# Random-feature linear attention and Sinkhorn-routed top-2 expert layer

A Trainium2 kernel in raw Bass, and a series of changes to it. Each change is traced through the code, then its result is given.

The kernel normalises NT = 32 token tiles, runs linear attention over NB = 16 batches of two tiles, and adds a top-2 expert layer whose routing comes from Sinkhorn iterations. Each engine has its own program in one block, ordered only by semaphores: `attend_early` runs the batches before `EARLY`, the expert phase follows, and `attend_late` finishes the remaining batches. Pool scatters rows of `xn` into `slots_x` in DRAM by the indices in `slot_i`, two scatters per tile; SP loads the slot tiles, the other engines compute the experts, and SP stores `slots_y`. Pool then gathers two rows per token into `y_back`, a ring of `RING` = 8 slots, and VectorE's `combine` adds them, weighted, into `acc` in NG = 8 groups of four tiles. SP stores each group of `acc` once both its expert rows and its attention projections are added.

## The inputs

The reference program's inputs, by name, type and shape:

~~~text
L0_attn_x: float32 [16, 256, 128]
L0_attn_w_qkv: float32 [128, 384]
L0_attn_w_out: float32 [128, 128]
L0_attn_b_out: float32 [128]
L0_attn_proj: float32 [16, 8, 32]
L0_ffn_router_w: float32 [8, 128]
L0_ffn_router_b: float32 [8]
L0_ffn_temperature: float32 [1]
L0_ffn_wg: float32 [8, 128, 256]
L0_ffn_wp: float32 [8, 128, 256]
L0_ffn_wo: float32 [8, 256, 128]
~~~

## The kernel

This version passes the check below. Parts that the changes do not touch are left out, as marked.

~~~python
from contextlib import ExitStack
import concourse.bass as bass
from concourse import mybir
F32 = mybir.dt.float32
F32R = mybir.dt.float32r
I32 = mybir.dt.int32
ALU = mybir.AluOpType
ACT = mybir.ActivationFunctionType
AX_X = mybir.AxisListType.X
P = 128
LN_EPS = 1e-5
DEN_EPS = 1e-6
GATE_EPS = 1e-8
SINKHORN_ITERS = 3
SQRT_TABLE = "sqrt_and_others"
EXP_LN_TABLE = "natural_log_exp_and_others"
def build_program(nc, x, wqT, wkT, wv, w_out, b_out, proj, router_wT, router_b, temperature, w_expert, out):
    D = wv.shape[0]
    NT = x.shape[1] // D
    NB = NT // 2
    HEADS, F = 16, proj.shape[1]
    HD = D // HEADS
    E = router_wT.shape[1]
    FF = w_expert.shape[2] // 3
    FC = FF // P
    FEAT = HEADS * F
    CH = FEAT // P
    HC = HEADS // CH
    VC = HC * HD
    AUG = VC + HC
    TOPK = 2
    ST = 256
    SLOT_TILES = (NT * P * TOPK - E) // ST + E
    LOOP = 6
    GROUP = 4
    NG = NT // GROUP
    RING = 8
    BY_ACT = 2
    LOOP_FROM = 2
    LINKS = 8
    LAST_LINKS = 3
    EARLY = 8
    slots_x = nc.dram_tensor("slots_x", [SLOT_TILES * ST, D], F32, kind="Internal").ap()
    slots_y = nc.dram_tensor("slots_y", [SLOT_TILES * ST, D], F32, kind="Internal").ap()
    with ExitStack() as ctx:
        def sb(name, shape, dt=F32):
            return ctx.enter_context(nc.sbuf_tensor(name, shape, dt))
        def sem(name):
            return ctx.enter_context(nc.semaphore(name))
        ident = sb("ident", [P, P])
        ones = sb("ones", [P, P])
        earlier = sb("earlier", [P, P])
        head_of_row = sb("head_of_row", [P, HEADS])
        chunk_mask = sb("chunk_mask", [P, AUG])
        rank_of_expert = sb("rank_of_expert", [P, E])
        tile_number = sb("tile_number", [P, SLOT_TILES, E])
        scan_keep = sb("scan_keep", [P, E, NT])
        eps_tile = sb("eps_tile", [P, 1])
        zeros = sb("zeros", [P, 2 * D])
        acc = sb("acc", [P, NT, D])
        xn = sb("xn", [P, NT, D])
        xnT = sb("xnT", [P, NT * P])
        wqT_sb, wkT_sb, wv_sb, w_out_sb = (sb(n, [P, D]) for n in ("wqT_sb", "wkT_sb", "wv_sb", "w_out_sb"))
        b_out_sb = sb("b_out_sb", [P, D])
        proj_sb = sb("proj_sb", [P, F])
        proj_diag = sb("proj_diag", [P, HEADS, F])
        w_feat = sb("w_feat", [P, 2, FEAT])
        router_sb = sb("router_sb", [P, E])
        router_b_sb = sb("router_b_sb", [P, E])
# ... lines 70 to 88 left out
        W = NT * E
# ... lines 90 to 95 left out
        gate_sum, gate_inv, best_rank = (sb(n, [P, NT]) for n in ("gate_sum", "gate_inv", "best_rank"))
        top = [sb(f"top{k}", [P, NT]) for k in range(TOPK)]
        chosen = [sb(f"chosen{k}", [P, W]) for k in range(TOPK)]
        is_best, ranked, mask = (sb(n, [P, W]) for n in ("is_best", "ranked", "mask"))
        top_sum, top_inv = sb("top_sum", [P, NT]), sb("top_inv", [P, NT])
        weight = [sb(f"weight{k}", [P, NT]) for k in range(TOPK)]
        totals, prefix, start = (sb(n, [P, E, NT]) for n in ("totals", "prefix", "start"))
        position, picked = sb("position", [P, W]), [sb(f"picked{k}", [P, W]) for k in range(TOPK)]
        padded_i, tiles_i = sb("padded_i", [P, E], I32), sb("tiles_i", [P, E], I32)
        tiles_f, tiles_end, first_slot = (sb(n, [P, E]) for n in ("tiles_f", "tiles_end", "first_slot"))
        slot_f = [sb(f"slot_f{k}", [P, NT]) for k in range(TOPK)]
        slot_i = [sb(f"slot_i{k}", [P, NT], I32) for k in range(TOPK)]
        past = sb("past", [P, SLOT_TILES, E])
        expert_f = sb("expert_f", [P, SLOT_TILES])
# ... lines 110 to 118 left out
        y_tile = [sb(f"y_tile{i}", [P, 2, D]) for i in range(2)]
        y_back = sb("y_back", [P, RING, TOPK, D])
        bank = [ctx.enter_context(nc.psum_tensor(f"bank{i}", [P, 512], F32)) for i in range(8)]
        V_BANK, Z_BANK, QT_BANK, KV_BANK, ROUTE_BANK = 0, 1, 5, 6, 7
        ND = CH * AUG
        x_landed = [sem(f"x_landed{g}") for g in range(NG)]
        feature_weights_landed, weights_landed, zeros_landed = (
            sem(n) for n in ("feature_weights_landed", "weights_landed", "zeros_landed"))
        zeros_set, consts_set, ident_set, chunk_mask_set = (
            sem(n) for n in ("zeros_set", "consts_set", "ident_set", "chunk_mask_set"))
        stats_done, moments_done, std_done, rstd_done, shift_done = (
            sem(n) for n in ("stats_done", "moments_done", "std_done", "rstd_done", "shift_done"))
        xn_by_dve, xn_by_act = sem("xn_by_dve"), sem("xn_by_act")
        xnT_ready, xnT_copied, scores_ready, base_added = (
            sem(n) for n in ("xnT_ready", "xnT_copied", "scores_ready", "base_added"))
        diag_ready, w_feat_ready, w_feat_copied = sem("diag_ready"), sem("w_feat_ready"), sem("w_feat_copied")
        xT_staged = [sem(f"xT_staged{i}") for i in range(2)]
        z_ready, z_negmax, z_shifted, feat_ready = (
            sem(n) for n in ("z_ready", "z_negmax", "z_shifted", "feat_ready"))
        v_ready, v_copied, kv_ready, kv_masked = (sem(n) for n in ("v_ready", "v_copied", "kv_ready", "kv_masked"))
        qT_ready, qT_copied, nd_ready, den_step, att_ready = (
            sem(n) for n in ("qT_ready", "qT_copied", "nd_ready", "den_step", "att_ready"))
        attT_ready, attT_copied, proj_ready, acc_added = (
            sem(n) for n in ("attT_ready", "attT_copied", "proj_ready", "acc_added"))
        route_step = sem("route_step")
        row_shifted, row_exped, row_summed, row_lned, row_normed = (
            sem(n) for n in ("row_shifted", "row_exped", "row_summed", "row_lned", "row_normed"))
        cols_in, col_maxed, col_summed, col_lned, col_normed, rows_in = (
            sem(n) for n in ("cols_in", "col_maxed", "col_summed", "col_lned", "col_normed", "rows_in"))
        gates_exped, mask_ready, counts_ready, slots_ready, experts_ready = (
            sem(n) for n in ("gates_exped", "mask_ready", "counts_ready", "slots_ready", "experts_ready"))
        scattered = sem("scattered")
        w_landed = [sem(f"w_landed{i}") for i in range(LOOP)]
        rows_landed = [sem(f"rows_landed{i}") for i in range(2)]
        y_stored = [sem(f"y_stored{i}") for i in range(2)]
        w_high_ready, w_low_ready, xT_high_ready, xT_low_ready = (
            sem(n) for n in ("w_high_ready", "w_low_ready", "xT_high_ready", "xT_low_ready"))
        xT_ready, up_ready, relu_done, hidden_ready, y_ready, y_copied = (
            sem(n) for n in ("xT_ready", "up_ready", "relu_done", "hidden_ready", "y_ready", "y_copied"))
        gathered = [sem(f"gathered{i}") for i in range(RING)]
        row_added = [sem(f"row{k}_added") for k in range(TOPK)]
        out_stored = sem("out_stored")
        N_FEATURE_WEIGHTS, N_WEIGHTS = 4, 5
        def routing_tile(j):
            return (j % 2) * NB + j // 2
        def by_tile(t):
            return t[:, :].rearrange("p (i e) -> p i e", e=E)
        def wide(t, n):
            return t[:, :].unsqueeze(2).broadcast_to([P, t.shape[1], n])
        def over_tiles(t, n):
            return t[:, :].unsqueeze(1).broadcast_to([P, n, t.shape[1]])
        def qT_bank(h, route):
            return QT_BANK if h == 0 or route else ROUTE_BANK
        def late(v, n):
            return not isinstance(v, int) or v >= n
        def attend_early(engine, step):
            step(-1, -1, 1, back=False, tail=False, route=True)
            step(0, 0, 0, tail=False, route=True)
            for b in range(1, LOOP_FROM):
                step(b, b // 2, b % 2)
            with engine.Fori(LOOP_FROM // 2, EARLY // 2) as i:
                step(2 * i, i, 0)
                step(2 * i + 1, i, 1)
        def attend_late(step):
            for b in range(EARLY, NB + 1):
                step(b, b // 2, b % 2, front=b + 1 < NB, back=b < NB)
        def ahead(n, q, r):
            return LOOP * q + r + n, q + (r + n) // LOOP, (r + n) % LOOP
        def before(q, r):
            return LOOP // 2 * q + r // 2
        def exists(k):
            return not isinstance(k, int) or k < SLOT_TILES
        def experts(engine, step):
            for k in range(LOOP):
                step(k // LOOP, k % LOOP)
            last = (SLOT_TILES - LOOP + 1) // LOOP
            with engine.Fori(1, last) as q:
                for r in range(LOOP):
                    step(q, r)
            for k in range(LOOP * last, SLOT_TILES):
                step(k // LOOP, k % LOOP)
        block = ctx.enter_context(nc.Block())
        @block.sync
        def _(sp):
            for g in range(NG):
                cols = slice(g * GROUP * D, (g + 1) * GROUP * D)
                sp.dma_start(acc[:, g * GROUP:(g + 1) * GROUP, :].rearrange("p j d -> p (j d)"),
                             x[:, cols]).then_inc(x_landed[g], 16)
            for dst, src in ((wv_sb[:, :], wv), (w_out_sb[:, :], w_out), (b_out_sb[:, :], b_out.broadcast_to([P, D])),
                             (router_b_sb[:, :], router_b.broadcast_to([P, E])),
                             (temp_sb[:, :], temperature.broadcast_to([P, 1]))):
                sp.dma_start(dst, src).then_inc(weights_landed, 16)
            sp.wait_ge(zeros_set, 1)
            ZR = ST * SLOT_TILES // P
            for r in range(0, ZR, 2):
                rows = slots_x.rearrange("(p r) d -> p (r d)", p=P)
                sp.dma_start(rows[:, r * D:(r + 2) * D], zeros[:, :]).then_inc(zeros_landed, 16)
            def stage(f_half, par):
                f = 2 * f_half + par
                sp.wait_ge(z_ready, 4 * (f - 1))
                sp.wait_ge(v_ready, f - 1)
                cols = bass.ds(f * (2 * P), 2 * P)
                sp.dma_start(xT_stage[par][:, :], xnT[:, cols]).then_inc(xT_staged[par], 16)
            sp.wait_ge(xnT_copied, NG)
            with sp.Fori(LOOP_FROM // 2, EARLY // 2) as i:
                stage(i, 1)
                stage(i + 1, 0)
            expert_reg = sp.alloc_register("expert_reg")
            ys = slots_y.rearrange("(k t p) d -> k p t d", t=2, p=P)
            xs = slots_x.rearrange("(k t p) d -> k p t d", t=2, p=P)
            def load_rows(k, q, r):
                if late(k, 2):
                    sp.wait_ge(xT_ready, k - 1)
                sp.dma_start(x_tile[r % 2][:, :, :],
                             xs[bass.ds(k, 1), :, :, :].rearrange("a p t d -> (a p) t d"))\
                    .then_inc(rows_landed[r % 2], 16)
            def load_weights(k, q, r):
                sp.reg_load(expert_reg, expert_i[0:1, bass.ds(k, 1)])
                e = bass.ds(sp.snap(expert_reg, min_val=0, max_val=E - 1), 1)
                if late(k, LOOP):
                    sp.wait_ge(y_ready, k - LOOP + 1)
                sp.dma_start(w_tile[r][:, :], w_expert[e, :, :].rearrange("a p n -> (a p) n"))\
                    .then_inc(w_landed[r], 16)
            def store_tile(k, q, r):
                sp.wait_ge(y_copied, k + 1)
                sp.dma_start(ys[bass.ds(k, 1), :, :, :].rearrange("a p t d -> (a p) t d"),
                             y_tile[r % 2][:, :, :]).then_inc(y_stored[r % 2], 16)
            def expert_step(q, r):
                weights, rows = ahead(LOOP - 1, q, r), ahead(4, q, r)
                if exists(weights[0]) and late(weights[0], LOOP):
                    load_weights(*weights)
                if exists(rows[0]):
                    load_rows(*rows)
                store_tile(*ahead(0, q, r))
            sp.wait_ge(experts_ready, 1)
            for k in range(LOOP):
                load_weights(*ahead(k, 0, 0))
            sp.wait_ge(scattered, 16 * NT * TOPK)
            for k in range(4):
                load_rows(*ahead(k, 0, 0))
            experts(sp, expert_step)
            for g in range(NG):
                sp.wait_ge(row_added[TOPK - 1], GROUP * (g + 1))
                sp.wait_ge(acc_added, GROUP // 2 * (g + 1))
                cols = slice(g * GROUP * D, (g + 1) * GROUP * D)
                sp.dma_start(out[:, cols], acc[:, g * GROUP:(g + 1) * GROUP, :].rearrange("p j d -> p (j d)"))\
                    .then_inc(out_stored, 16)
            sp.wait_ge(out_stored, 16 * NG)
        @block.gpsimd
        def _(pool):
            pool.memset(zeros[:, :], 0.0).then_inc(zeros_set, 1)
            pool.memset(ident[:, :], 0.0).then_inc(zeros_set, 1)
            pool.memset(eps_tile[:, :], LN_EPS).then_inc(consts_set, 1)
            pool.memset(ones[:, :], 1.0).then_inc(consts_set, 1)
            pool.memset(head_of_row[:, :], 1.0).then_inc(zeros_set, 1)
            pool.memset(earlier[:, :], 1.0).then_inc(zeros_set, 1)
            pool.memset(scan_keep[:, :, :], 1.0).then_inc(zeros_set, 1)
            for i in range(2):
                pool.memset(v_aug[i][:, :, :, VC:AUG], 1.0).then_inc(consts_set, 1)
            pool.wait_ge(zeros_set, 5)
            pool.affine_select(out=ident[:, :], in_=ident[:, :], compare_op=ALU.not_equal, fill=1.0, base=0,
                               pattern=[[-1, P]], channel_multiplier=1).then_inc(ident_set, 1)
            pool.affine_select(out=head_of_row[:, :], in_=head_of_row[:, :], compare_op=ALU.is_ge, fill=0.0, base=0,
                               pattern=[[-HD, HEADS]], channel_multiplier=1).then_inc(zeros_set, 1)
            pool.affine_select(out=earlier[:, :], in_=earlier[:, :], compare_op=ALU.is_ge, fill=0.0, base=-1,
                               pattern=[[1, P]], channel_multiplier=-1).then_inc(consts_set, 1)
            pool.wait_ge(zeros_set, 6)
            pool.affine_select(out=head_of_row[:, :], in_=head_of_row[:, :], compare_op=ALU.is_ge, fill=0.0,
                               base=HD - 1, pattern=[[HD, HEADS]], channel_multiplier=-1).then_inc(ident_set, 1)
            pool.memset(scan_keep[:, :, 0:1], 0.0).then_inc(consts_set, 1)
            pool.iota(rank_of_expert[:, :], pattern=[[-1, E]], base=E, channel_multiplier=0,
                      allow_small_or_imprecise_dtypes=True).then_inc(consts_set, 1)
            pool.iota(tile_number[:, :, :], pattern=[[1, SLOT_TILES], [0, E]], base=0, channel_multiplier=0,
                      allow_small_or_imprecise_dtypes=True).then_inc(consts_set, 1)
            pool.wait_ge(weights_landed, 16 * N_WEIGHTS)
            for g in range(NG):
                tiles = acc[:, g * GROUP:(g + 1) * GROUP, :]
                pool.wait_ge(xn_by_dve, g + 1)
                pool.wait_ge(xn_by_act, g + 1)
                pool.tensor_tensor(tiles, tiles, xn[:, g * GROUP:(g + 1) * GROUP, :], ALU.add)\
                    .then_inc(base_added, 1)
                pool.wait_ge(base_added, 2 * g + 1)
                pool.tensor_tensor(tiles, tiles, over_tiles(b_out_sb, GROUP), ALU.add).then_inc(base_added, 1)
            pool.wait_ge(zeros_landed, 16 * (ST * SLOT_TILES // P // 2))
            for k in range(TOPK):
                pool.wait_ge(slots_ready, k + 1)
                for j in range(NT):
                    i = routing_tile(j)
                    pool.indirect_dma_start(slots_x, bass.IndirectOffsetOnAxis(slot_i[k][:, i:i + 1], 0),
                                            xn[:, j, :], None).then_inc(scattered, 16)
            def weights_low(k, q, r):
                pool.wait_ge(w_high_ready, k + 1)
                pool.tensor_tensor(w_low[r % 2][:, :], w_tile[r][:, 0:2 * FF], w_high[r % 2][:, :].bitcast(F32),
                                   ALU.subtract).then_inc(w_low_ready, 1)
            experts(pool, lambda q, r: weights_low(*ahead(0, q, r)))
            pool.wait_ge(y_stored[0], 16 * ((SLOT_TILES + 1) // 2))
            pool.wait_ge(y_stored[1], 16 * (SLOT_TILES // 2))
            for j in range(NT):
                i = routing_tile(j)
                if j >= RING:
                    pool.wait_ge(row_added[1], j - RING + 1)
                for k in range(TOPK):
                    pool.indirect_dma_start(y_back[:, j % RING, k, :], None, slots_y,
                                            bass.IndirectOffsetOnAxis(slot_i[k][:, i:i + 1], 0))\
                        .then_inc(gathered[j % RING], 16)
            for r in range(RING):
                pool.wait_ge(gathered[r], 16 * TOPK * (NT // RING))
        CONSTS = 8
        @block.tensor
        def _(pe):
            def feature_weights():
                pe.wait_ge(diag_ready, 1)
                diag = proj_diag[:, :, :].rearrange("p h f -> p (h f)")
                pe.matmul(bank[2][:, :], wkT_sb[:, :], diag, start=True, stop=True).then_inc(w_feat_ready, 1)
                pe.matmul(bank[3][:, :], wqT_sb[:, :], diag, start=True, stop=True).then_inc(w_feat_ready, 1)
            def keep_warm(n, free_bank):
                for _ in range(n):
                    pe.matmul(bank[free_bank][:, 0:P], ones[:, :], ones[:, :], start=True, stop=True)
            def transposes(g):
                if g >= 2:
                    pe.wait_ge(xnT_copied, g - 1)
                pe.wait_ge(xn_by_dve, g + 1)
                pe.wait_ge(xn_by_act, g + 1)
                for t in range(GROUP):
                    mm = pe.transpose(bank[g % 2][:, t * P:(t + 1) * P], xn[:, g * GROUP + t, :], ident[:, :])
                mm.then_inc(xnT_ready, 1)
            def router(g):
                pe.wait_ge(xnT_copied, g + 1)
                for t in range(GROUP):
                    j = g * GROUP + t
                    i = routing_tile(j)
                    mm = pe.matmul(bank[ROUTE_BANK][:, i * E:(i + 1) * E], xnT[:, j * P:(j + 1) * P],
                                   router_sb[:, :], start=True, stop=True)
                mm.then_inc(scores_ready, 1)
# ... lines 353 to 363 left out
            def xT(f, par, half):
                if isinstance(f, int):
                    return xnT[:, (2 * f + half) * P:(2 * f + half + 1) * P]
                return xT_stage[par][:, half * P:(half + 1) * P]
            def z(n, f, f_half, par):
                if n == 0 and not isinstance(f, int):
                    pe.wait_ge(xT_staged[par], 16 * (f_half + par - LOOP_FROM // 2))
                if late(f, 1):
                    pe.wait_ge(z_shifted, 4 * f + n - 3)
                pe.matmul(bank[Z_BANK + n][:, :], xT(f, par, n % 2), w_feat[:, n // 2, :],
                          start=True, stop=True).then_inc(z_ready, 1)
            def v(f, par):
                if late(f, 1):
                    pe.wait_ge(v_copied, f)
                for h in range(2):
                    mm = pe.matmul(bank[V_BANK][:, h * P:(h + 1) * P], xT(f, par, h),
                                   wv_sb[:, :], start=True, stop=True)
                mm.then_inc(v_ready, 1)
            def kv(b, par):
                pe.wait_ge(feat_ready, 4 * b + 2)
                pe.wait_ge(v_copied, b + 1)
                if late(b, 1):
                    pe.wait_ge(att_ready, b)
                if isinstance(b, int) and b == EARLY:
                    pe.wait_ge(y_copied, SLOT_TILES)
                for c in range(CH):
# ... lines 390 to 393 left out
            def qT(h, b, par, route):
# ... lines 395 to 397 left out
                elif h == 1:
                    pe.wait_ge(slots_ready, TOPK)
                    pe.wait_ge(qT_copied, 2 * b)
                elif late(b, 2):
# ... lines 402 to 406 left out
            def numden(b, par):
                pe.wait_ge(qT_copied, 2 * b + 2)
                pe.wait_ge(kv_masked, b + 1)
                for h in range(2):
                    for c in range(CH):
                        at = ND + (h * CH + c) * AUG
                        mm = pe.matmul(bank[KV_BANK][:, at:at + AUG], qT_sb[h][:, c * P:(c + 1) * P],
                                       kv_sb[par][:, c, :], start=True, stop=True)
                mm.then_inc(nd_ready, 1)
            def attention_T(b):
                pe.wait_ge(att_ready, b + 1)
                for h in range(2):
                    mm = pe.transpose(bank[V_BANK][:, (2 + h) * P:(3 + h) * P], att[:, h * P:(h + 1) * P],
                                      ident[:, :])
                mm.then_inc(attT_ready, 1)
            def project(b, last, route):
                pe.wait_ge(attT_copied, b + 1)
                if not last:
                    pe.wait_ge(qT_copied, 2 * b + (4 if route else 3))
                for h in range(2):
                    mm = pe.matmul(bank[QT_BANK][:, h * P:(h + 1) * P], attT[:, h * P:(h + 1) * P],
                                   w_out_sb[:, :], start=True, stop=True)
                mm.then_inc(proj_ready, 1)
# ... lines 430 to 451 left out
            def step(b, b_half, par, front=True, back=True, tail=True, route=False):
                f, f_half, f_par = b + 1, b_half + par, 1 - par
                link = LINKS * f if route else None
                if front:
                    z(0, f, f_half, f_par)
# ... lines 457 to 498 left out
            def rows_T(k, q, r):
                pe.wait_ge(rows_landed[r % 2], 16 * (before(q, r) + 1))
                if late(k, 2):
                    pe.wait_ge(xT_low_ready, k - 1)
                for t in range(2):
                    mm = pe.transpose(bank[r % 2][:, t * P:(t + 1) * P], x_tile[r % 2][:, t, :], ident[:, :])
                mm.then_inc(xT_ready, 1)
# ... lines 506 to 529 left out
            def expert_step(q, r):
                if exists(ahead(2, q, r)[0]):
                    rows_T(*ahead(2, q, r))
                if exists(ahead(1, q, r)[0]):
                    up(*ahead(1, q, r))
                down(*ahead(0, q, r))
            pe.wait_ge(v_copied, EARLY + 1)
            pe.wait_ge(z_shifted, 4 * (EARLY + 1))
            pe.wait_ge(acc_added, EARLY - 1)
            pe.wait_ge(att_ready, EARLY)
            rows_T(0, 0, 0)
            rows_T(1, 0, 1)
# ... lines 542 to 545 left out
        def _(act):
# ... lines 547 to 551 left out
            def root(g):
                act.wait_ge(moments_done, g + 1)
                tiles = slice(g * GROUP, (g + 1) * GROUP)
                act.activation(std[:, tiles], moments[:, tiles, 1], ACT.Sqrt, bias=eps_tile[:, :])\
                    .then_inc(std_done, 1)
            def normalise(g):
                act.wait_ge(shift_done, g + 1)
                for j in range((g + 1) * GROUP - BY_ACT, (g + 1) * GROUP):
                    ins = act.activation(xn[:, j, :], acc[:, j, :], ACT.Identity, bias=shift[:, j:j + 1],
                                         scale=rstd[:, j:j + 1])
                ins.then_inc(xn_by_act, 1)
            def copy_xnT(g):
                act.wait_ge(xnT_ready, g + 1)
                act.copy(xnT[:, g * GROUP * P:(g + 1) * GROUP * P], bank[g % 2][:, :]).then_inc(xnT_copied, 1)
# ... lines 566 to 577 left out
            def features(n, f, par):
                act.wait_ge(z_shifted, 4 * f + n + 1)
                if late(f, 2):
                    if n < 2:
                        act.wait_ge(kv_ready, f - 1)
                    else:
                        act.wait_ge(qT_ready, 2 * f - 4 + n - 1)
                act.activation(feat[par][n][:, :], z_sb[n][:, :], ACT.Exp).then_inc(feat_ready, 1)
            def copy_v(f, par):
                act.wait_ge(v_ready, f + 1)
                if late(f, 2):
                    act.wait_ge(kv_ready, f - 1)
                act.copy(v_aug[par][:, :, :, 0:VC], bank[V_BANK][:, 0:2 * P]
                         .rearrange("p (h c v) -> p h c v", h=2, c=CH)).then_inc(v_copied, 1)
            def copy_qT(h, b, route):
                act.wait_ge(qT_ready, 2 * b + h + 1)
                if late(b, 1):
                    act.wait_ge(nd_ready, b)
                act.copy(qT_sb[h][:, :], bank[qT_bank(h, route)][:, :]).then_inc(qT_copied, 1)
            def copy_attT(b):
                act.wait_ge(attT_ready, b + 1)
                if late(b, 1):
                    act.wait_ge(proj_ready, b)
                act.copy(attT[:, :], bank[V_BANK][:, 2 * P:4 * P]).then_inc(attT_copied, 1)
# ... lines 602 to 619 left out
            def step(b, b_half, par, front=True, back=True, tail=True, route=False):
                f, f_par = b + 1, 1 - par
                link = LINKS * f if route else None
                def links(*slots):
                    for n in slots:
                        if route:
                            route_link(link + n)
# ... lines 627 to 650 left out
            def rows_high(k, q, r):
                act.wait_ge(xT_ready, k + 1)
                if late(k, 2):
                    act.wait_ge(up_ready, 2 * k - 2)
                act.copy(xT_high[r % 2][:, :], bank[r % 2][:, 0:ST]).then_inc(xT_high_ready, 1)
            def weights_high(k, q, r):
                act.wait_ge(w_landed[r], 16 * (q + 1))
                act.copy(w_high[r % 2][:, :], w_tile[r][:, 0:2 * FF]).then_inc(w_high_ready, 1)
            def relu(k, q, r):
                act.wait_ge(up_ready, 2 * k + 1)
                if late(k, 2):
                    act.wait_ge(hidden_ready, k - 1)
                act.activation(gate_act[r % 2][:, :], bank[2 + r % 2][:, :], ACT.Relu).then_inc(relu_done, 1)
            def expert_step(q, r):
                if exists(ahead(2, q, r)[0]):
                    rows_high(*ahead(2, q, r))
                    weights_high(*ahead(2, q, r))
                if exists(ahead(1, q, r)[0]):
                    relu(*ahead(1, q, r))
# ... lines 670 to 677 left out
        def _(dve):
# ... lines 679 to 684 left out
            def statistics(g):
                dve.wait_ge(x_landed[g], 16)
                for t in range(GROUP):
                    ins = dve.bn_stats(stats[:, g * GROUP + t, :], acc[:, g * GROUP + t, :])
                ins.then_inc(stats_done, 1)
                dve.wait_ge(stats_done, g + 1)
                for t in range(GROUP):
                    ins = dve.bn_aggr(moments[:, g * GROUP + t, :], stats[:, g * GROUP + t, :])
                ins.then_inc(moments_done, 1)
            def normalise(g):
# ... lines 695 to 700 left out
                for t in range(GROUP - BY_ACT):
                    j = g * GROUP + t
                    ins = dve.tensor_scalar(xn[:, j, :], acc[:, j, :], moments[:, j, 0:1], rstd[:, j:j + 1],
                                            ALU.subtract, ALU.mult)
                ins.then_inc(xn_by_dve, 1)
# ... lines 706 to 715 left out
            def args(n):
                return bank[Z_BANK + n][:, :].rearrange("p (h f) -> p h f", f=F)
            def z_max(n, f):
                dve.wait_ge(z_ready, 4 * f + n + 1)
                dve.tensor_reduce(neg_max[n][:, :], args(n), AX_X, ALU.max, negate=True).then_inc(z_negmax, 1)
            def z_shift(n, f):
                dve.wait_ge(z_negmax, 4 * f + n + 1)
                if late(f, 1):
                    dve.wait_ge(feat_ready, 4 * f + n - 3)
                dve.tensor_tensor(z_sb[n][:, :].rearrange("p (h f) -> p h f", f=F), args(n), wide(neg_max[n], F),
                                  ALU.add).then_inc(z_shifted, 1)
            def mask_kv(b, par):
                dve.wait_ge(kv_ready, b + 1)
                if late(b, 2):
                    dve.wait_ge(nd_ready, b - 1)
                dve.tensor_tensor(kv_sb[par][:, :, :], bank[KV_BANK][:, 0:CH * AUG].rearrange("p (c a) -> p c a", c=CH),
                                  over_tiles(chunk_mask, CH), ALU.mult).then_inc(kv_masked, 1)
            nd = bank[KV_BANK][:, ND:ND + 2 * CH * AUG].rearrange("p (c a) -> p c a", a=AUG)
            def denominators(b):
                dve.wait_ge(nd_ready, b + 1)
                dve.tensor_scalar(den[:, :, :], nd[:, :, VC:AUG], DEN_EPS, None, ALU.add).then_inc(den_step, 1)
            def invert(b):
                dve.wait_ge(den_step, 2 * b + 1)
                dve.reciprocal(inv_den[:, :, :], den[:, :, :]).then_inc(den_step, 1)
            def divide(b):
                dve.wait_ge(den_step, 2 * b + 2)
                if late(b, 1):
                    dve.wait_ge(attT_ready, b)
                dve.tensor_tensor(att[:, :].rearrange("p (c m d) -> p c m d", c=2 * CH, m=HC),
                                  nd[:, :, 0:VC].rearrange("p c (m d) -> p c m d", m=HC),
                                  inv_den[:, :, :].unsqueeze(3).broadcast_to([P, 2 * CH, HC, HD]), ALU.mult)\
                    .then_inc(att_ready, 1)
            def add_projection(b):
                dve.wait_ge(proj_ready, b + 1)
                if not late(b, 1):
                    dve.wait_ge(base_added, 2 * NG)
                tiles = acc[:, bass.ds(2 * b, 2), :]
                dve.tensor_tensor(tiles, bank[QT_BANK][:, 0:2 * P].rearrange("p (t d) -> p t d", t=2), tiles, ALU.add)\
                    .then_inc(acc_added, 1)
            def combine(g, k):
                if k == 0:
                    dve.wait_ge(acc_added, min((g + 1) * GROUP // 2, EARLY + g))
                for j in range(g * GROUP, (g + 1) * GROUP):
                    if k == 0:
                        dve.wait_ge(gathered[j % RING], 16 * TOPK * (j // RING + 1))
                    else:
                        dve.wait_ge(row_added[0], j + 1)
                    i = routing_tile(j)
                    dve.scalar_tensor_tensor(acc[:, j, :], y_back[:, j % RING, k, :], weight[k][:, i:i + 1],
                                             acc[:, j, :], ALU.mult, ALU.add).then_inc(row_added[k], 1)
            own = [0]
            def settle(ins):
                own[0] += 1
                ins.then_inc(route_step, 1)
                dve.wait_ge(route_step, own[0])
            def choose(k, values):
                settle(dve.tensor_reduce(top[k][:, :], by_tile(values), AX_X, ALU.max))
                settle(dve.tensor_tensor(by_tile(is_best), by_tile(values), wide(top[k], E), ALU.is_equal))
                settle(dve.tensor_tensor(by_tile(ranked), by_tile(is_best), over_tiles(rank_of_expert, NT), ALU.mult))
                settle(dve.tensor_reduce(best_rank[:, :], by_tile(ranked), AX_X, ALU.max))
                settle(dve.tensor_tensor(by_tile(chosen[k]), by_tile(ranked), wide(best_rank, E), ALU.is_equal))
            def route_link(n):
                it, part = n // 5, n % 5
                if n < 5 * SINKHORN_ITERS:
                    if part == 0:
                        if it == 0:
                            dve.wait_ge(scores_ready, NG)
                            settle(dve.tensor_tensor(
                                by_tile(scores), bank[ROUTE_BANK][:, 0:W].rearrange("p (i e) -> p i e", e=E),
                                over_tiles(router_b_sb, NT), ALU.add))
                            settle(dve.tensor_scalar(scores[:, :], scores[:, :], inv_temp[:, :], None, ALU.mult))
                            src = scores[:, :]
                        else:
                            dve.wait_ge(rows_in, it)
                            src = bank[ROUTE_BANK][:, W:2 * W]
# ... lines 791 to 809 left out
                elif n == 5 * SINKHORN_ITERS:
                    dve.wait_ge(gates_exped, 1)
                    settle(dve.tensor_reduce(gate_sum[:, :], by_tile(gate_exp), AX_X, ALU.add))
                    settle(dve.tensor_scalar(gate_sum[:, :], gate_sum[:, :], GATE_EPS, None, ALU.add))
                    settle(dve.reciprocal(gate_inv[:, :], gate_sum[:, :]))
                    settle(dve.tensor_tensor(by_tile(gates), by_tile(gate_exp), wide(gate_inv, E), ALU.mult))
# ... lines 816 to 822 left out
                elif n == 5 * SINKHORN_ITERS + 3:
                    settle(dve.tensor_tensor(top_sum[:, :], top[0][:, :], top[1][:, :], ALU.add))
                    settle(dve.tensor_scalar(top_sum[:, :], top_sum[:, :], GATE_EPS, None, ALU.add))
                    settle(dve.reciprocal(top_inv[:, :], top_sum[:, :]))
                    for k in range(TOPK):
                        settle(dve.tensor_tensor(weight[k][:, :], top[k][:, :], top_inv[:, :], ALU.mult))
            def place():
# ... lines 830 to 832 left out
                settle(dve.tensor_tensor_scan(prefix[:, :, :].rearrange("p e i -> p (e i)"),
                                              scan_keep[:, :, :].rearrange("p e i -> p (e i)"),
                                              totals[:, :, :].rearrange("p e i -> p (e i)"), 0.0, ALU.mult, ALU.add))
                settle(dve.tensor_scalar(padded_i[:, :], prefix[:, :, NT - 1], float(ST - 1), None, ALU.add))
                settle(dve.tensor_scalar(tiles_i[:, :], padded_i[:, :], ST.bit_length() - 1, None,
                                         ALU.logical_shift_right))
                settle(dve.tensor_copy(tiles_f[:, :], tiles_i[:, :]))
                settle(dve.tensor_tensor_scan(tiles_end[:, :], ones[:, 0:E], tiles_f[:, :], 0.0, ALU.mult, ALU.add))
                settle(dve.tensor_tensor(first_slot[:, :], tiles_end[:, :], tiles_f[:, :], ALU.subtract))
                settle(dve.tensor_scalar(first_slot[:, :], first_slot[:, :], float(ST), None, ALU.mult))
                settle(dve.tensor_tensor(start[:, :, :], prefix[:, :, :], totals[:, :, :], ALU.subtract))
                settle(dve.tensor_tensor(start[:, :, :], start[:, :, :], wide(first_slot, NT), ALU.add))
                settle(dve.tensor_tensor(by_tile(position), bank[ROUTE_BANK][:, 0:W].rearrange("p (i e) -> p i e", e=E),
                                         start[:, :, :].rearrange("p e i -> p i e"), ALU.add))
                for k in range(TOPK):
                    settle(dve.tensor_tensor(picked[k][:, :], chosen[k][:, :], position[:, :], ALU.mult))
                    settle(dve.tensor_reduce(slot_f[k][:, :], by_tile(picked[k]), AX_X, ALU.add))
                    dve.tensor_copy(slot_i[k][:, :], slot_f[k][:, :]).then_inc(slots_ready, 1)
                settle(dve.tensor_tensor(past[:, :, :], tile_number[:, :, :], over_tiles(tiles_end, SLOT_TILES), ALU.is_ge))
                settle(dve.tensor_reduce(expert_f[:, :], past[:, :, :], AX_X, ALU.add))
                dve.tensor_scalar(expert_i[:, :], expert_f[:, :], float(E - 1), None, ALU.min).then_inc(experts_ready, 1)
            def step(b, b_half, par, front=True, back=True, tail=True, route=False, group=None):
                f = b + 1
                link = LINKS * f if route else None
                divides = tail and not (isinstance(b, int) and b == EARLY)
                if divides:
                    denominators(b - 1)
# ... lines 860 to 877 left out
                if back and not route:
                    mask_kv(b, par)
                if group is not None:
                    combine(group, 0)
                if front:
                    z_max(2, f)
                if group is not None:
                    combine(group, 1)
                if route:
# ... lines 887 to 901 left out
                if tail:
                    if group is not None:
                        dve.wait_ge(row_added[TOPK - 1], (group + 1) * GROUP)
                    add_projection(b - 1)
                if front and not route:
# ... lines 907 to 909 left out
            dve.wait_ge(weights_landed, 16 * N_WEIGHTS)
            settle(dve.tensor_scalar(temp_lim[:, :], temp_sb[:, :], 0.1, None, ALU.max))
            settle(dve.reciprocal(inv_temp[:, :], temp_lim[:, :]))
            attend_early(dve, step)
            denominators(EARLY - 1)
            invert(EARLY - 1)
            divide(EARLY - 1)
            def rows_low(k, q, r):
                dve.wait_ge(xT_high_ready, k + 1)
                dve.tensor_tensor(xT_low[r % 2][:, :], bank[r % 2][:, 0:ST], xT_high[r % 2][:, :].bitcast(F32),
                                  ALU.subtract).then_inc(xT_low_ready, 1)
            def multiply(k, q, r):
                dve.wait_ge(relu_done, k + 1)
                dve.wait_ge(up_ready, 2 * k + 2)
                if late(k, 2):
                    dve.wait_ge(y_ready, k - 1)
                dve.tensor_tensor(hidden[r % 2][:, :, :].rearrange("p c s -> p (c s)"), bank[4 + r % 2][:, :],
                                  gate_act[r % 2][:, :], ALU.mult).then_inc(hidden_ready, 1)
            def copy_y(k, q, r):
                dve.wait_ge(y_ready, k + 1)
                if late(k, 2):
                    dve.wait_ge(y_stored[r % 2], 16 * before(q, r))
                dve.tensor_copy(y_tile[r % 2][:, :, :].rearrange("p t d -> p (t d)"), bank[6 + r % 2][:, 0:2 * D])\
                    .then_inc(y_copied, 1)
            def expert_step(q, r):
                if exists(ahead(2, q, r)[0]):
                    rows_low(*ahead(2, q, r))
                if exists(ahead(1, q, r)[0]):
                    multiply(*ahead(1, q, r))
                copy_y(*ahead(0, q, r))
# ... lines 940 to 943 left out
            def late_step(b, b_half, par, front, back):
                group = b - EARLY - 1 if EARLY < b <= EARLY + NG else None
                step(b, b_half, par, front=front, back=back, group=group)
            attend_late(late_step)
            for g in range(NB - EARLY, NG):
                combine(g, 0)
                combine(g, 1)
def kernel(L0_attn_x, L0_attn_w_qkv, L0_attn_w_out, L0_attn_b_out, L0_attn_proj, L0_ffn_router_w, L0_ffn_router_b,
# ... lines 952 to 956 left out
    B, T, D = x.shape
    NT = B * T // P
    w_qkv = np.asarray(L0_attn_w_qkv)
    wg, wp, wo = (np.asarray(a) for a in (L0_ffn_wg, L0_ffn_wp, L0_ffn_wo))
    E, _, FF = wg.shape
# ... lines 962 to 977 left out
    args = [nc.dram_tensor(n, a.shape, mybir.dt.from_np(a.dtype), kind="ExternalInput").ap() for n, a in arrays.items()]
    out = nc.dram_tensor("out_dram", (P, NT * D), F32, kind="ExternalOutput").ap()
# ... lines 980 to 984 left out
~~~

## The check

Each version is built for the chip and then run in the instruction-level simulator with its race detector on. The run must end, and the outputs must be finite and agree with the reference within bounds. A version can fail by a data race (a PSUM bank conflict among them), a semaphore race, a deadlock, NaN or inf, wrong values, a read of memory that it has not written, or a refusal by the build. The simulator fills memory that was never written with NaN and refuses most reads of bytes that still belong to an earlier tile.

## Change 1, to the kernel above

~~~diff
--- before.py
+++ after.py
@@ -39,7 +39,8 @@
     LOOP_FROM = 2
     LINKS = 8
     LAST_LINKS = 3
-    EARLY = 8
+    EARLY = 14
+    PER_BATCH = 5
     slots_x = nc.dram_tensor("slots_x", [SLOT_TILES * ST, D], F32, kind="Internal").ap()
     slots_y = nc.dram_tensor("slots_y", [SLOT_TILES * ST, D], F32, kind="Internal").ap()
     with ExitStack() as ctx:
@@ -147,7 +148,7 @@
             sem(n) for n in ("cols_in", "col_maxed", "col_summed", "col_lned", "col_normed", "rows_in"))
         gates_exped, mask_ready, counts_ready, slots_ready, experts_ready = (
             sem(n) for n in ("gates_exped", "mask_ready", "counts_ready", "slots_ready", "experts_ready"))
-        scattered = sem("scattered")
+        scattered = [sem(f"scattered{i}") for i in range(2)]
         w_landed = [sem(f"w_landed{i}") for i in range(LOOP)]
         rows_landed = [sem(f"rows_landed{i}") for i in range(2)]
         y_stored = [sem(f"y_stored{i}") for i in range(2)]
@@ -253,7 +254,8 @@
             sp.wait_ge(experts_ready, 1)
             for k in range(LOOP):
                 load_weights(*ahead(k, 0, 0))
-            sp.wait_ge(scattered, 16 * NT * TOPK)
+            for i in range(2):
+                sp.wait_ge(scattered[i], 16 * NT * TOPK // 2)
             for k in range(4):
                 load_rows(*ahead(k, 0, 0))
             experts(sp, expert_step)
@@ -304,8 +306,12 @@
                 pool.wait_ge(slots_ready, k + 1)
                 for j in range(NT):
                     i = routing_tile(j)
+                    n = k * NT + j
+                    if n >= 2:
+                        pool.wait_ge(scattered[n % 2], 16 * (n // 2))
+                    pool.wait_ge(z_shifted, 4 * LOOP_FROM + 4 * n // PER_BATCH)
                     pool.indirect_dma_start(slots_x, bass.IndirectOffsetOnAxis(slot_i[k][:, i:i + 1], 0),
-                                            xn[:, j, :], None).then_inc(scattered, 16)
+                                            xn[:, j, :], None).then_inc(scattered[n % 2], 16)
             def weights_low(k, q, r):
                 pool.wait_ge(w_high_ready, k + 1)
                 pool.tensor_tensor(w_low[r % 2][:, :], w_tile[r][:, 0:2 * FF], w_high[r % 2][:, :].bitcast(F32),
~~~

This raises `EARLY` to 14, splits `scattered` into two alternating semaphores that leave at most two scatters in flight, and paces scatters by `z_shifted`. Two things are to be checked: whether every `z_shifted` value the scatter loop awaits is reached without any step needing the expert phase, and whether the waits on `scattered[0]` and `scattered[1]` together cover every write to `slots_x` before `load_rows` reads it.

`attend_early` now runs `step` for `b` from -1 to 13, so the fronts `f` are 0 to 14. `z_shift(n, f)` adds 1 to `z_shifted`, four per front: 60 in all, the count that `pe.wait_ge(z_shifted, 4 * (EARLY + 1))` demands before `rows_T(0, 0, 0)`. There are 64 scatters, so `4 * LOOP_FROM + 4 * n // PER_BATCH` peaks at 8 + 252 // 5 = 58. `z_shift` waits for `z_negmax` and `feat_ready`; SP's `stage` waits for `z_ready` and `v_ready`, ahead of its `scattered` waits. Behind `feat_ready`, `features` waits for `kv_ready` and `qT_ready`, and `kv` asks for `y_copied` only at `b` == `EARLY`, which no early step reaches. Every awaited value arrives without the expert phase.

Even `n` raise `scattered[0]` and odd `n` raise `scattered[1]`, 32 scatters each. Before scatter `n`, `16 * (n // 2)` is the sum of all earlier scatters on its semaphore, so partial counts of two DMAs never mix. SP awaits 16 * 32 * 2 // 2 = 512 on each, the whole total of 32 × 16. By the Trainium skill's page "DMA: Bandwidth & Descriptors", the full count means the data landed. The zero fills of `slots_x` are covered too, because Pool waits for `zeros_landed` before its first scatter. `load_rows` stands after both waits and reads finished rows.

Verdict: it passes the check.

Result: the version passed the check.

## Change 2, on top of change 1

~~~diff
--- before.py
+++ after.py
@@ -39,8 +39,7 @@
     LOOP_FROM = 2
     LINKS = 8
     LAST_LINKS = 3
-    EARLY = 14
-    PER_BATCH = 5
+    EARLY = 8
     slots_x = nc.dram_tensor("slots_x", [SLOT_TILES * ST, D], F32, kind="Internal").ap()
     slots_y = nc.dram_tensor("slots_y", [SLOT_TILES * ST, D], F32, kind="Internal").ap()
     with ExitStack() as ctx:
@@ -156,7 +155,7 @@
             sem(n) for n in ("w_high_ready", "w_low_ready", "xT_high_ready", "xT_low_ready"))
         xT_ready, up_ready, relu_done, hidden_ready, y_ready, y_copied = (
             sem(n) for n in ("xT_ready", "up_ready", "relu_done", "hidden_ready", "y_ready", "y_copied"))
-        gathered = [sem(f"gathered{i}") for i in range(RING)]
+        gathered = [[sem(f"gathered{k}_{i}") for i in range(RING)] for k in range(TOPK)]
         row_added = [sem(f"row{k}_added") for k in range(TOPK)]
         out_stored = sem("out_stored")
         N_FEATURE_WEIGHTS, N_WEIGHTS = 4, 5
@@ -309,7 +308,6 @@
                     n = k * NT + j
                     if n >= 2:
                         pool.wait_ge(scattered[n % 2], 16 * (n // 2))
-                    pool.wait_ge(z_shifted, 4 * LOOP_FROM + 4 * n // PER_BATCH)
                     pool.indirect_dma_start(slots_x, bass.IndirectOffsetOnAxis(slot_i[k][:, i:i + 1], 0),
                                             xn[:, j, :], None).then_inc(scattered[n % 2], 16)
             def weights_low(k, q, r):
@@ -324,11 +322,14 @@
                 if j >= RING:
                     pool.wait_ge(row_added[1], j - RING + 1)
                 for k in range(TOPK):
+                    if j >= 1:
+                        pool.wait_ge(gathered[k][(j - 1) % RING], 16 * ((j - 1) // RING + 1))
                     pool.indirect_dma_start(y_back[:, j % RING, k, :], None, slots_y,
                                             bass.IndirectOffsetOnAxis(slot_i[k][:, i:i + 1], 0))\
-                        .then_inc(gathered[j % RING], 16)
-            for r in range(RING):
-                pool.wait_ge(gathered[r], 16 * TOPK * (NT // RING))
+                        .then_inc(gathered[k][j % RING], 16)
+            for k in range(TOPK):
+                for r in range(RING):
+                    pool.wait_ge(gathered[k][r], 16 * (NT // RING))
         CONSTS = 8
         @block.tensor
         def _(pe):
@@ -762,9 +763,8 @@
                 if k == 0:
                     dve.wait_ge(acc_added, min((g + 1) * GROUP // 2, EARLY + g))
                 for j in range(g * GROUP, (g + 1) * GROUP):
-                    if k == 0:
-                        dve.wait_ge(gathered[j % RING], 16 * TOPK * (j // RING + 1))
-                    else:
+                    dve.wait_ge(gathered[k][j % RING], 16 * (j // RING + 1))
+                    if k == 1:
                         dve.wait_ge(row_added[0], j + 1)
                     i = routing_tile(j)
                     dve.scalar_tensor_tensor(acc[:, j, :], y_back[:, j % RING, k, :], weight[k][:, i:i + 1],
~~~

This restores `EARLY` to 8, drops the `z_shifted` pacing, and gives each of the `TOPK` gathers its own `gathered` ring, with each gather waiting for its predecessor. Two things are to be checked: whether each `gathered[k][j % RING]` wait in `combine` counts exactly the gather that fills the `y_back` row it reads, and whether a `y_back` slot is refilled only after both `combine` passes have read it.

`combine` issues `dve.wait_ge(gathered[k][j % RING], 16 * (j // RING + 1))`. Only gathers of the same `k` and residue post there, 16 each, so tile 3 needs 16 and tile 11 needs 32. The next gather on that semaphore, tile `j + 8`, is held by `pool.wait_ge(row_added[1], j - RING + 1)` and cannot fill the sum early. Pool's new wait likewise asks for the full sum through tile `j - 1`. Each count names one gather, the one writing `y_back[:, j % RING, k, :]`.

Before refilling slot 0 for tile 8, Pool needs `row_added[1]` at 1. Tile 0's second pass posts it, behind `dve.wait_ge(row_added[0], j + 1)`, the first pass; later counts follow tile order because VectorE's queue is a strict FIFO (the Trainium skill's page "PSUM — Partial Sum Buffer"). Both rows are read before either is overwritten. Group `g` needs gathers through tile 4g + 3, which need 4g - 4 finished rows, so the ring moves.

The dropped `z_shifted` wait guarded no scatter operand: `slots_ready` and `zeros_landed` still precede the scatters.

Verdict: it passes the check.

Result: the version passed the check.

## Change 3, to the kernel above

~~~diff
--- before.py
+++ after.py
@@ -39,7 +39,8 @@
     LOOP_FROM = 2
     LINKS = 8
     LAST_LINKS = 3
-    EARLY = 8
+    EARLY = 14
+    PER_BATCH = 5
     slots_x = nc.dram_tensor("slots_x", [SLOT_TILES * ST, D], F32, kind="Internal").ap()
     slots_y = nc.dram_tensor("slots_y", [SLOT_TILES * ST, D], F32, kind="Internal").ap()
     with ExitStack() as ctx:
~~~

This raises `EARLY` from 8 to 14, moving six batches ahead of the expert phase, and defines `PER_BATCH`, which no printed line reads. Two things are to be checked: whether the scatters into `slots_x`, issued with one shared `scattered` semaphore, stay correctly ordered beside the longer early loop, and whether `late_step` and the closing `combine` loop still cover every group after its `add_projection`.

Pool issues 64 scatters after `zeros_landed`, after `slots_ready` for its `k`, and after `xn_by_dve` and `xn_by_act` for all 8 groups. Each adds 16 to `scattered`, 1024 in all, and its only printed wait is SP's `sp.wait_ge(scattered, 16 * NT * TOPK)`, also 1024, so no scatter can be outstanding when it passes. SP's stage loop, now trips 1 to 6, stands before that wait; it copies `xnT` into `xT_stage` for `f` = 3 to 14 and waits only for `z_ready` and `v_ready`. It touches neither `slots_x` nor `xn`, so the scatters stay ordered against `load_rows`.

`attend_late` now takes `b` = 14, 15 and 16, with `group` None, 0 and 1; the closing loop `range(NB - EARLY, NG)` takes groups 2 to 7, so all 8 are covered once. `combine(g, 0)` awaits `acc_added` at min(2(g + 1), 14 + g), which is 2(g + 1): both projections of its four tiles. Tails from step 1 on give 14 counts before step 15 and 15 before step 16. Step 16 adds projection 15, making the 16 that group 7 awaits.

Verdict: it passes the check.

Result: the version passed the check.

## Change 4, on top of change 2

~~~diff
--- before.py
+++ after.py
@@ -39,7 +39,8 @@
     LOOP_FROM = 2
     LINKS = 8
     LAST_LINKS = 3
-    EARLY = 8
+    EARLY = 14
+    PER_BATCH = 5
     slots_x = nc.dram_tensor("slots_x", [SLOT_TILES * ST, D], F32, kind="Internal").ap()
     slots_y = nc.dram_tensor("slots_y", [SLOT_TILES * ST, D], F32, kind="Internal").ap()
     with ExitStack() as ctx:
@@ -308,6 +309,7 @@
                     n = k * NT + j
                     if n >= 2:
                         pool.wait_ge(scattered[n % 2], 16 * (n // 2))
+                    pool.wait_ge(z_shifted, 4 * LOOP_FROM + 4 * n // PER_BATCH)
                     pool.indirect_dma_start(slots_x, bass.IndirectOffsetOnAxis(slot_i[k][:, i:i + 1], 0),
                                             xn[:, j, :], None).then_inc(scattered[n % 2], 16)
             def weights_low(k, q, r):
~~~

This raises `EARLY` to 14 and makes each scatter also wait for a `z_shifted` count derived from `PER_BATCH`. Two things are to be checked: whether the largest `z_shifted` count awaited is reached by batches that need nothing from the expert phase, and whether `combine`, now sharing steps with only two late batches, still takes every group after its projections and keeps the `gathered` ring moving.

The expression `4 * LOOP_FROM + 4 * n // PER_BATCH` groups as 8 + (4n) // 5. The last scatter has `n` = 63 and awaits 58. With `EARLY` at 14, `attend_early` runs fronts `f` = 0 to 14, and four shifts each bring `z_shifted` to 60, the value PE itself demands before `rows_T(0, 0, 0)`. `z_shift` waits for `z_negmax` and `feat_ready`, and `stage` for `z_ready` and `v_ready`; none of these is posted by a scatter or an expert. Behind `feat_ready`, `features` waits for `kv_ready` and `qT_ready`, and `kv` asks for `y_copied` only at `b` == `EARLY`, which no early step reaches. The largest count arrives before the expert phase.

Late steps 15 and 16 carry groups 0 and 1, and `range(NB - EARLY, NG)` carries 2 to 7. `combine(g, 0)` awaits `acc_added` at 2(g + 1): 2 of 14 at step 15, 4 of 15 at step 16, and 16 for group 7 after step 16's `add_projection(b - 1)`.

Groups 0 and 1 use tiles 0 to 7, gathered without a `row_added` wait. Group `g` beyond needs tile 4g + 3, which needs `row_added[1]` at 4g - 4, met by groups 0 to g - 2. Each gather's wait on its predecessor needs only that DMA, so the ring advances.

Verdict: it passes the check.

Result: the version passed the check.

## Change 5, to the kernel above

~~~diff
--- before.py
+++ after.py
@@ -317,6 +317,8 @@
                 i = routing_tile(j)
                 if j >= RING:
                     pool.wait_ge(row_added[1], j - RING + 1)
+                if j >= 1:
+                    pool.wait_ge(gathered[(j - 1) % RING], 16 * (TOPK * ((j - 1) // RING) + 1))
                 for k in range(TOPK):
                     pool.indirect_dma_start(y_back[:, j % RING, k, :], None, slots_y,
                                             bass.IndirectOffsetOnAxis(slot_i[k][:, i:i + 1], 0))\
~~~

This makes the Pool queue wait, before the gathers of tile `j`, until `gathered[(j - 1) % RING]` shows one 16-count more than its earlier rounds. Two things are to be checked: whether that count, on a semaphore raised by both gathers of tile `j - 1`, identifies one completed gather, and whether `combine` still waits for both gathers before reading `y_back`.

For each tile Pool issues two gathers, `k` = 0 and 1, back to back, and both end in `.then_inc(gathered[j % RING], 16)`. No wait stands between them. At `j` = 1 the new line evaluates to `gathered[0]` >= 16 * (2 * 0 + 1) = 16, while both gathers of tile 0 can be in flight and the semaphore is heading for 32. The Trainium skill's page "DMA: Bandwidth & Descriptors" says a DMA posts its 16 as separate engine completions, and that two DMAs in flight on one semaphore fill each other's count. Either gather can bring the value to 16, or ten completions of one and six of the other. The count identifies no completed gather.

`combine` keeps `16 * TOPK * (j // RING + 1)`, which is 32 for tiles 0 to 7: the sum of both gathers. Tile `j + 8` is held behind `row_added[1]`, so that read of `y_back` is sound. The new wait protects no bytes, so a chip's data would not be harmed; the check's rule against an ambiguous wait is broken at the first such wait, before tile 1's gathers.

Verdict: it fails with a semaphore race.

Result: the version failed with a semaphore race.

~~~text
SemaphoreRace: Pool (I-861) waits for semaphore $186 gathered0 >= 16, which can be met by Pool (I-855) (incremented it to 16) and also by Pool (I-858) (incremented it to 32): on hardware the wait may pass after either.
~~~
